# A change to a kernel

A Trainium2 kernel in raw Bass. Each change is traced through the code before it is run; then its result is given, and at the end why.

## The inputs

The reference program's inputs, by name, type and shape:

~~~text
x: float32 [4, 512, 512]
fside_BxS2xS2_0: float32 [4, 512, 512]
ctx_1024: float32 [4, 512, 256]
L0_ffn_gate_w: float32 [8, 512]
L0_ffn_w1: float32 [8, 512, 2048]
L0_ffn_b1: float32 [8, 2048]
L0_ffn_w2: float32 [8, 2048, 512]
L0_ffn_b2: float32 [8, 512]
~~~

## The kernel

This version passes the check below. Parts that the changes do not touch are left out, as marked.

~~~python
from contextlib import ExitStack
import concourse.bass as bass
from concourse import mybir
ALU = mybir.AluOpType
ACT = mybir.ActivationFunctionType
F32 = mybir.dt.float32
F32R = mybir.dt.float32r
BF16 = mybir.dt.bfloat16
U32 = mybir.dt.uint32
AX = mybir.AxisListType
ds = bass.ds
P = 128
QEPS = 1e-06
QMAX = 127.0
LN_EPS = 1e-05
ROUND = 12582912.0
EULER = 2.718281828459045
def xattn_ffn(
    nc: bass.Bass,
    x: bass.AP,
    gate_up: bass.AP,
    ctx_w: bass.AP,
# ... lines 23 to 27 left out
    out: bass.AP,
):
    B, T, D = x.shape
    O = gate_up.shape[1]
    I = ctx_w.shape[2]
    E, _, DFF = w1.shape
    TOPK = 2
    LANES = 2
    ROUNDS = B // LANES
    BY_ACT, BY_DVE = (), (0, 1)
    TT = T // P
    KD = D // P
    KI = I // P
    OT = O // P
    NT = B * TT
    FT = 4
    GROUPS = DFF // (FT * P)
    PAIRS = TOPK * GROUPS // 2
    assert O == 2 * I and T == 512 and D == 512 and OT == TT == KD == 4
    x_v = x.rearrange("b (p j) d -> b p j d", j=TT)
# ... lines 48 to 53 left out
    with ExitStack() as ctx:
        def sb(name, shape, dt=F32, stack=ctx):
            return stack.enter_context(nc.sbuf_tensor(name, shape, dt))
        def sem(name):
            return ctx.enter_context(nc.semaphore(name))
        def lanes(name):
            return [sem(f"{name}{q}") for q in range(LANES)]
        bank = [ctx.enter_context(nc.psum_tensor(f"bank{i}", [P, 512], F32)) for i in range(8)]
        res = sb("res", [P, NT, D])
        xt_hi = sb("xt_hi", [P, KD, B * T], F32R)
        xt_lo = sb("xt_lo", [P, KD, B * T], F32R)
        ident = sb("ident", [P, P])
# ... lines 66 to 91 left out
        early = ExitStack()
        def lane_sb(name, shape, dt=F32):
            return [sb(f"{name}{q}", shape, dt, early) for q in range(LANES)]
        wt = lane_sb("wt", [P, OT, D])
        cx = lane_sb("cx", [P, OT, I])
        xn = lane_sb("xn", [P, TT, D])
        xs = lane_sb("xs", [P, TT, D])
        ws = lane_sb("ws", [P, OT, D])
        xq = lane_sb("xq", [P, KD, T], BF16)
        wq = lane_sb("wq", [P, KD, O], BF16)
        av = lane_sb("av", [P, TT, I])
        wsc_row = lane_sb("wsc_row", [P, O])
        amax_x = lane_sb("amax_x", [P, D])
        amax_w = lane_sb("amax_w", [P, D])
        amax_c = lane_sb("amax_c", [P, I])
        stats = lane_sb("stats", [P, TT, 6])
        mv = lane_sb("mv", [P, TT, 2])
        var_e = lane_sb("var_e", [P, TT])
        rstd = lane_sb("rstd", [P, TT])
        nmr = lane_sb("nmr", [P, TT])
        cmax = lane_sb("cmax", [P, 2, KD])
        cclip = lane_sb("cclip", [P, 2, KD])
        crec = lane_sb("crec", [P, KD])
        ratio = lane_sb("ratio", [P, KD])
        sroot = lane_sb("sroot", [P, KD])
        smooth = lane_sb("smooth", [P, 2, KD])
        rmax = lane_sb("rmax", [P, 2, TT])
        scale = lane_sb("scale", [P, 2, TT])
        rscale = lane_sb("rscale", [P, 2, TT])
        early.close()
        raw1 = sb("raw1", [P, FT, KD, P])
# ... lines 123 to 132 left out
        own_wait = sem("own_wait")
        x_load = [sem(f"x_load{b}") for b in range(B)]
        wt_load = [sem(f"wt_load{b}") for b in range(B)]
        cx_load = [sem(f"cx_load{b}") for b in range(B)]
        gw_load = sem("gw_load")
        x_in, wt_in, cx_in = lanes("x_in"), lanes("wt_in"), lanes("cx_in")
        srow_ready, wmul_ready = lanes("srow_ready"), lanes("wmul_ready")
        a_ready, res_added = lanes("a_ready"), lanes("res_added")
        dve_link = sem("dve_link")
        pool_link = sem("pool_link")
        gwt_ps, gwt_ready = sem("gwt_ps"), sem("gwt_ready")
        var_ready, rstd_ready, nmr_ready = lanes("var_ready"), lanes("rstd_ready"), lanes("nmr_ready")
        xn_ready, xn2_ready = lanes("xn_ready"), lanes("xn2_ready")
# ... lines 146 to 152 left out
        xt_ps, wt_ps = lanes("xt_ps"), lanes("wt_ps")
        xq_ready, wq_ready = lanes("xq_ready"), lanes("wq_ready")
        wrow_ps, wrow_ready = lanes("wrow_ps"), lanes("wrow_ready")
        prod_ready = lanes("prod_ready")
# ... lines 157 to 161 left out
        logcol_ps, lsub_ready, lexp_ready = sem("logcol_ps"), sem("lsub_ready"), sem("lexp_ready")
        raw1_load = [sem(f"raw1_load{s}") for s in range(FT)]
        raw2_load = [sem(f"raw2_load{s}") for s in range(FT)]
        b1_load, b2_load = sem("b1_load"), sem("b2_load")
        b1_ps, b1_ready = sem("b1_ps"), sem("b1_ready")
        raw_in = sem("raw_in")
        w_hi_ready, w_ready = sem("w_hi_ready"), sem("w_ready")
        up_ready, hid_ready, h_ready = sem("up_ready"), sem("hid_ready"), sem("h_ready")
        y_ready, y_free = sem("y_ready"), sem("y_free")
        stored = sem("stored")
        MULS = 2 * OT
        up_bank, y_bank = bank[0:2], bank[4:8]
        STEPS = FT * B
        block = ctx.enter_context(nc.Block())
        @block.sync
        def _(sp):
            sp.dma_start(gw_rows[:, :], gate_w).then_inc(gw_load, 16)
            for r in range(ROUNDS):
                for q in range(LANES):
                    b = r * LANES + q
                    sp.dma_start(res[:, b * TT:(b + 1) * TT, :], x_v[b]).then_inc(x_load[b], 16)
                    if r:
                        sp.wait_ge(wmul_ready[q], MULS * (r - 1) + OT)
                    sp.dma_start(wt[q][:, :, :], wt_v[b]).then_inc(wt_load[b], 16)
                    if r:
                        sp.wait_ge(wmul_ready[q], MULS * r)
                    sp.dma_start(cx[q][:, :, :], cx_v[b]).then_inc(cx_load[b], 16)
                for q in range(LANES):
                    b = r * LANES + q
                    sp.wait_ge(x_load[b], 16)
                    sp.sem_inc(x_in[q], 1)
                    sp.wait_ge(wt_load[b], 16)
                    sp.sem_inc(wt_in[q], 1)
                    sp.wait_ge(cx_load[b], 16)
                    sp.sem_inc(cx_in[q], 1)
            sp.wait_ge(top_ready, 1)
            def value_of(k):
                return sp.value_load(top_i[0:1, k:k + 1], min_val=0, max_val=E - 1)
            expert = [value_of(0)]
            def load_unit(e, u, s):
                sp.dma_start(raw1[:, s, :, :], w1_v[ds(e, 1), ds(u, 1)].rearrange("e u p k f -> (e u p) k f")
                             ).then_inc(raw1_load[s], 16)
                sp.dma_start(raw2[:, s, :], w2_v[ds(e, 1), ds(u, 1)].rearrange("e u f d -> (e u f) d")
                             ).then_inc(raw2_load[s], 16)
            for s in range(FT):
                load_unit(expert[0], s, s)
# ... lines 208 to 214 left out
            for s in range(FT):
                sp.wait_ge(raw1_load[s], 16)
                sp.sem_inc(raw_in, 1)
                sp.wait_ge(raw2_load[s], 16)
                sp.sem_inc(raw_in, 1)
            for g in range(1, TOPK * GROUPS):
                for s in range(FT):
                    sp.wait_ge(w_ready, 2 * ((g - 1) * FT + s) + 2)
                    load_unit(expert[g // GROUPS], (g % GROUPS) * FT + s, s)
                    sp.wait_ge(raw1_load[s], 16 * (g + 1))
                    sp.sem_inc(raw_in, 1)
                    sp.wait_ge(raw2_load[s], 16 * (g + 1))
                    sp.sem_inc(raw_in, 1)
            before = TT + (TOPK * GROUPS - 1) * NT
# ... lines 229 to 236 left out
        def _(pool):
# ... lines 238 to 243 left out
            g.iota(iota8[:, :], pattern=[[1, E]], base=0, channel_multiplier=0,
                   allow_small_or_imprecise_dtypes=True)
            pool.wait_ge(pool_link, 1)
            g.affine_select(out=ident[:, :], in_=ident[:, :], compare_op=ALU.not_equal, fill=1.0, base=0,
                            pattern=[[-1, P]], channel_multiplier=1).then_inc(consts_ready, 1)
            def root(q, i, c, n):
                pool.wait_ge(ratio_ready[q], 2 * i + c)
                g.tensor_tensor(sroot[q][:, 0:n], ratio[q][:, 0:n], half[:, 0:n], ALU.pow).then_inc(root_ready[q], 1)
            def smooth_weight(q, i, c, src, n):
                pool.wait_ge(srow_ready[q], 2 * i + c)
                for j in range(OT):
                    g.tensor_tensor(ws[q][:, j, 0:n], src[q][:, j, :], wsc_row[q][:, 0:n], ALU.mult
                                    ).then_inc(wmul_ready[q], 1)
            def gate_up_product(q, i):
                for j in range(TT):
                    pool.wait_ge(silu_ready[q], TT * i + j + 1)
                    g.tensor_tensor(av[q][:, j, :], av[q][:, j, :], xn[q][:, j, I:O], ALU.mult
                                    ).then_inc(a_ready[q], 1)
            def add_residual(q, i):
                for j in range(TT):
                    pool.wait_ge(y_down[q], TT * i + j + 1)
                    pool.sem_inc(own_wait, 1)
                    r = res[:, ds((LANES * i + q) * TT + j, 1), :].rearrange("p o d -> p (o d)")
                    g.tensor_tensor(r, r, xs[q][:, j, :], ALU.add).then_inc(res_added[q], 1)
            def round_weight(q, i, c, n):
                pool.wait_ge(wscale_ready[q], 2 * i + c)
                pool.sem_inc(own_wait, 1)
                for j in range(OT):
                    v = ws[q][:, j, 0:n]
                    g.tensor_scalar(v, v, rscale[q][:, 1, j:j + 1], ROUND, ALU.mult, ALU.add
                                    ).then_inc(wr_ready[q], 1)
            def inv_std(q, i, c):
                pool.wait_ge(var_ready[q], 2 * i + c)
                g.tensor_tensor(rstd[q][:, :], var_e[q][:, :], neg_half[:, :], ALU.pow).then_inc(rstd_ready[q], 1)
            with pool.Fori(0, ROUNDS) as i:
                for q in range(LANES):
                    inv_std(q, i, 1)
                for q in range(LANES):
                    root(q, i, 1, KD)
                for q in range(LANES):
                    smooth_weight(q, i, 1, wt, D)
                for q in range(LANES):
                    round_weight(q, i, 1, D)
                for q in range(LANES):
                    gate_up_product(q, i)
                for q in range(LANES):
                    root(q, i, 2, KI)
                for q in range(LANES):
                    smooth_weight(q, i, 2, cx, I)
# ... lines 293 to 296 left out
                for q in range(LANES):
                    inv_std(q, i, 2)
            pool.wait_ge(lsub_ready, TOPK)
            g.tensor_tensor(lexp[:, :, :].rearrange("p k n -> p (k n)"), euler[:, :],
                            lsub[:, :, :].rearrange("p k n -> p (k n)"), ALU.pow).then_inc(lexp_ready, 1)
        @block.tensor
        def _(pe):
            t = nc.tensor
            def bk(q, k):
                return bank[4 * q + k]
            pe.wait_ge(consts_ready, 1)
            pe.wait_ge(gw_load, 16)
            for k in range(KD):
                last = t.transpose(bank[0][:, k * E:(k + 1) * E], gw_rows[:, k * P:(k + 1) * P], ident[0:E, 0:E])
            last.then_inc(gwt_ps, 1)
            def transpose_wmax(q, i):
                pe.wait_ge(amaxw_ready[q], i + 1)
                if q == 0:
                    pe.wait_ge(gwt_ready, 1)
                for k in range(KD):
                    last = t.transpose(bk(q, 0)[:, k * P:(k + 1) * P], amax_w[q][:, k * P:(k + 1) * P], ident[:, :])
                last.then_inc(amaxw_t[q], 1)
            def transpose_cmax(q, i):
                pe.wait_ge(amaxc_ready[q], i + 1)
                for k in range(KI):
                    last = t.transpose(bk(q, 1)[:, k * P:(k + 1) * P], amax_c[q][:, k * P:(k + 1) * P], ident[:, :])
                last.then_inc(amaxc_t[q], 1)
            def transpose_xmax(q, i, c, n, to):
                pe.wait_ge(amaxx_ready[q], 2 * i + c)
                for k in range(n):
                    last = t.transpose(bk(q, to)[:, k * P:(k + 1) * P], amax_x[q][:, k * P:(k + 1) * P], ident[:, :])
                last.then_inc(amaxx_t[q], 1)
            def spread(dst, col):
                return t.matmul(dst, col.to_broadcast([P, P]), ident[:, :], start=True, stop=True)
            def smooth_to_rows(q, i, c, n, to):
                pe.wait_ge(smooth_ready[q], 2 * i + c)
                for w in range(2):
                    b, o = to[w]
                    for k in range(n):
                        last = spread(bk(q, b)[:, o + k * P:o + (k + 1) * P], smooth[q][:, w, k:k + 1])
                    last.then_inc(smooth_rows[q], 1)
            def transpose_x(q, i, c, n, to):
                base = i * (KD + KI) + (c - 1) * KD
                for k in range(n):
                    for j in range(TT):
                        if k == 0:
                            pe.wait_ge(xr_ready[q], 2 * TT * i + TT * (c - 1) + j + 1)
                        last = t.transpose(bk(q, to[k])[:, j * P:(j + 1) * P], xs[q][:, j, k * P:(k + 1) * P],
                                           ident[:, :])
                    last.then_inc(xt_ps[q], 1)
                return base
            def transpose_w(q, i, c, n, to, free):
                for k in range(n):
                    if free is not None:
                        free(k)
                    for j in range(OT):
                        if k == 0:
                            pe.wait_ge(wr_ready[q], 2 * OT * i + OT * (c - 1) + j + 1)
                        last = t.transpose(bk(q, to[k])[:, j * P:(j + 1) * P], ws[q][:, j, k * P:(k + 1) * P],
                                           ident[:, :])
                    last.then_inc(wt_ps[q], 1)
            def scales_to_row(q, i, c, to):
                pe.wait_ge(wscale_ready[q], 2 * i + c)
                for j in range(OT):
                    last = spread(bk(q, to)[:, j * P:(j + 1) * P], scale[q][:, 1, j:j + 1])
                last.then_inc(wrow_ps[q], 1)
            NQ = KD + KI
            def product(q, i, c, n):
                done = NQ * i + (KD if c == 1 else NQ)
                pe.wait_ge(xq_ready[q], done)
                pe.wait_ge(wq_ready[q], done)
                pe.wait_ge(wrow_ready[q], 2 * i + c)
                for j in range(TT):
                    for k in range(n):
                        last = t.matmul(bk(q, j)[:, 0:O], xq[q][:, k, j * P:(j + 1) * P], wq[q][:, k, :],
                                        start=(k == 0), stop=(k == n - 1))
                    last.then_inc(prod_ready[q], 1)
            def transpose_xn2(q, i):
                for k in range(KD):
                    for j in range(TT):
                        if k == 0:
                            pe.wait_ge(xn2_ready[q], TT * i + j + 1)
                        last = t.transpose(bk(q, k)[:, j * P:(j + 1) * P], xn[q][:, j, k * P:(k + 1) * P],
                                           ident[:, :])
                    last.then_inc(xn2t_ps[q], 1)
            def router(q, i):
                pe.wait_ge(lo_ready[q], KD * i + KD)
                at = (LANES * i + q) * T
                n = 0
                for k in range(KD):
                    for a, v in ((gwt_hi, xt_hi), (gwt_hi, xt_lo), (gwt_lo, xt_hi)):
                        last = t.matmul(bk(q, 3)[0:E, :], a[:, k, :], v[:, k, ds(at, T)],
                                        start=(n == 0), stop=(n == 3 * KD - 1))
                        n += 1
                last.then_inc(logit_ps[q], 1)
            with pe.Fori(0, ROUNDS) as i:
# ... lines 393 to 400 left out
                for q in range(LANES):
                    pe.wait_ge(xq_ready[q], NQ * i + 1)
                    scales_to_row(q, i, 1, 0)
                    def free(k, q=q):
                        if k < KD - 1:
                            pe.wait_ge(xq_ready[q], NQ * i + k + 2)
                        else:
                            pe.wait_ge(wrow_ready[q], 2 * i + 1)
# ... lines 409 to 414 left out
                for q in range(LANES):
                    transpose_xmax(q, i, 2, KI, 0)
                for q in range(LANES):
                    smooth_to_rows(q, i, 2, KI, ((1, 0), (0, 0)))
                for q in range(LANES):
                    transpose_x(q, i, 2, KI, (2, 3))
                for q in range(LANES):
                    transpose_w(q, i, 2, KI, (0, 1), None)
                    pe.wait_ge(xq_ready[q], NQ * i + KD + 1)
                    scales_to_row(q, i, 2, 2)
                for q in range(LANES):
                    product(q, i, 2, KI)
                for q in range(LANES):
                    transpose_xn2(q, i)
                for q in range(LANES):
                    router(q, i)
            pe.wait_ge(sum_ready, 1)
            t.matmul(bank[1][:, 0:E], logit_sum[:, 0:1].to_broadcast([E, P]), ident[0:E, 0:E],
                     start=True, stop=True).then_inc(sumrow_ps, 1)
            for n in range(NT):
                last = t.transpose(bank[3][:, n * E:(n + 1) * E], logits_t[:, n * P:(n + 1) * P], ident[0:E, 0:E])
            last.then_inc(logcol_ps, 1)
            pe.wait_ge(b1_load, 16 * TOPK)
            t.transpose(bank[2][:, 0:TOPK * GROUPS * FT], b1_rows[:, :],
                        ident[0:TOPK * GROUPS * FT, 0:TOPK * GROUPS * FT]).then_inc(b1_ps, 1)
            def up(group, h, f, at):
                pe.wait_ge(w_ready, 2 * (group * FT + f) + 1)
                n = 0
                for k in range(KD):
                    for a, v in ((w1_hi, xt_hi), (w1_hi, xt_lo), (w1_lo, xt_hi)):
                        last = t.matmul(up_bank[f % 2][:, :], a[h][:, f, k, :], v[:, k, ds(at, T)],
                                        start=(n == 0), stop=(n == 3 * KD - 1))
                        n += 1
                last.then_inc(up_ready, 1)
            def down(group, h, f, b):
                pe.wait_ge(w_ready, 2 * (group * FT + f) + 2)
                pe.wait_ge(h_ready, group * STEPS + b * FT + f + 1)
                for j in range(TT):
# ... lines 453 to 455 left out
                    for a, v in ((h_hi, w2_hi), (h_hi, w2_lo), (h_lo, w2_hi)):
                        last = t.matmul(y_bank[j][:, :], a[f % 2][:, j * P:(j + 1) * P], v[h][:, f, :],
                                        start=(f == 0 and n == 0), stop=(f == FT - 1 and n == 2),
                                        skip_group_check=True)
                        n += 1
                    if f == FT - 1:
# ... lines 462 to 478 left out
            up(0, 0, 0, 0)
            with pe.Fori(0, PAIRS - 1) as p:
                pair_of_groups(p, False)
            pair_of_groups(PAIRS - 1, True)
        @block.scalar
        def _(act):
            s = nc.scalar
            def bk(q, k):
                return bank[4 * q + k]
            def normalise(q, i):
                act.wait_ge(nmr_ready[q], i + 1)
                act.sem_inc(own_wait, 1)
                b = LANES * i + q
                for j in range(TT):
                    s.activation(xn[q][:, j, :], res[:, ds(b * TT + j, 1), :].rearrange("p o d -> p (o d)"),
                                 ACT.Identity, bias=nmr[q][:, j:j + 1], scale=rstd[q][:, j:j + 1]
                                 ).then_inc(xn_ready[q], 1)
            def keep_smooth_row(q, i, c, n, frm):
                act.wait_ge(smooth_rows[q], 4 * i + 2 * c)
                s.copy(wsc_row[q][:, 0:n], bk(q, frm)[:, 0:n]).then_inc(srow_ready[q], 1)
            def round_x(q, i, c, n):
                act.wait_ge(xscale_ready[q], 2 * i + c)
                for j in range(TT):
                    v = xs[q][:, j, 0:n]
                    s.activation(v, v, ACT.Copy, bias=ROUND, scale=rscale[q][:, 0, j:j + 1]
                                 ).then_inc(xr_ready[q], 1)
            NQ = KD + KI
            def integers_x(q, i, c, n, frm):
                for k in range(n):
                    act.wait_ge(xt_ps[q], NQ * i + (c - 1) * KD + k + 1)
                    s.activation(xq[q][:, k, :], bk(q, frm[k])[:, :], ACT.Copy, bias=-ROUND).then_inc(xq_ready[q], 1)
            def integers_w(q, i, c, n, frm):
                for k in range(n):
                    act.wait_ge(wt_ps[q], NQ * i + (c - 1) * KD + k + 1)
                    s.activation(wq[q][:, k, :], bk(q, frm[k])[:, :], ACT.Copy, bias=-ROUND).then_inc(wq_ready[q], 1)
            def keep_scale_row(q, i, c, frm):
                act.wait_ge(wrow_ps[q], 2 * i + c)
                s.copy(wsc_row[q][:, :], bk(q, frm)[:, :]).then_inc(wrow_ready[q], 1)
            with act.Fori(0, ROUNDS) as i:
                for q in range(LANES):
                    normalise(q, i)
                for q in range(LANES):
                    keep_smooth_row(q, i, 1, D, 3)
                for q in range(LANES):
                    round_x(q, i, 1, D)
                for q in range(LANES):
                    integers_x(q, i, 1, KD, (0, 1, 2, 3))
                    keep_scale_row(q, i, 1, 0)
                for q in BY_ACT:
                    integers_w(q, i, 1, KD, (1, 2, 3, 0))
                for q in range(LANES):
                    for j in range(TT):
                        act.wait_ge(gu_ready[q], TT * i + j + 1)
                        s.activation(av[q][:, j, :], xn[q][:, j, 0:I], ACT.Silu).then_inc(silu_ready[q], 1)
                for q in range(LANES):
                    keep_smooth_row(q, i, 2, I, 0)
                for q in range(LANES):
                    round_x(q, i, 2, I)
                for q in range(LANES):
                    integers_x(q, i, 2, KI, (2, 3))
                    keep_scale_row(q, i, 2, 2)
                for q in BY_ACT:
                    integers_w(q, i, 2, KI, (0, 1))
                for q in range(LANES):
                    at = (LANES * i + q) * T
                    for k in range(KD):
                        act.wait_ge(xn2t_ps[q], KD * i + k + 1)
                        s.copy(xt_hi[:, k, ds(at, T)], bk(q, k)[:, :]).then_inc(hi_ready[q], 1)
                for q in range(LANES):
                    act.wait_ge(logit_ps[q], i + 1)
                    b = LANES * i + q
                    s.activation(logits_t[:, ds(b * T, T)], bk(q, 3)[0:E, :], ACT.Copy,
                                 accum_out=logit_part[:, ds(b, 1)]).then_inc(logit_ready[q], 1)
            def split_hi(n, w1_at, w2_at):
                act.wait_ge(raw_in, 2 * n + 1)
                s.copy(w1_at[1], w1_at[0]).then_inc(w_hi_ready, 1)
                act.wait_ge(raw_in, 2 * n + 2)
                s.copy(w2_at[1], w2_at[0]).then_inc(w_hi_ready, 1)
            for f in range(FT):
                split_hi(f, (raw1[:, f], w1_hi[0][:, f]), (raw2[:, f], w2_hi[0][:, f]))
                if f == 0:
                    act.wait_ge(b1_ps, 1)
                    s.copy(b1_col[:, :], bank[2][:, 0:TOPK * GROUPS * FT]).then_inc(b1_ready, 1)
                    act.wait_ge(b1_ready, 1)
            def pair_of_groups(p, final):
                for h in range(2):
                    group = 2 * p + h
                    with act.Fori(0, B) as b:
                        for f in range(FT):
                            act.wait_ge(up_ready, group * STEPS + b * FT + f + 1)
                            col = group * FT + f
                            bias = b1_col[:, ds(col, 1)]
                            s.activation(hid[f % 2][:, :], up_bank[f % 2][:, :], ACT.Gelu_apprx_tanh,
                                         bias=bias).then_inc(hid_ready, 1)
                            s.activation(h_hi[f % 2][:, :], up_bank[f % 2][:, :], ACT.Gelu_apprx_tanh,
                                         bias=bias).then_inc(hid_ready, 1)
                            nxt = 1 - h
                            if f == 2 and not (final and h):
                                n = (group + 1) * FT + b
                                act.wait_ge(raw_in, 2 * n + 2)
                                s.copy(w1_hi[nxt][:, ds(b, 1)], raw1[:, ds(b, 1)]).then_inc(w_hi_ready, 1)
                                s.copy(w2_hi[nxt][:, ds(b, 1)], raw2[:, ds(b, 1)]).then_inc(w_hi_ready, 1)
            with act.Fori(0, PAIRS - 1) as p:
                pair_of_groups(p, False)
            pair_of_groups(PAIRS - 1, True)
        @block.vector
        def _(dve):
            v = nc.vector
            def bk(q, k):
                return bank[4 * q + k]
            chain = [0, 0]
            def link(ins):
                chain[0] += 1
                ins.then_inc(dve_link, 1)
                dve.wait_ge(dve_link, chain[1] + chain[0])
            dve.wait_ge(gwt_ps, 1)
            g_ps = bank[0][:, 0:KD * E].rearrange("p (k e) -> p k e", e=E)
            link(v.tensor_copy(gwt_hi[:, :, :], g_ps))
            v.tensor_tensor(gwt_lo[:, :, :], g_ps, gwt_hi[:, :, :].bitcast(F32), ALU.subtract).then_inc(gwt_ready, 1)
            def moments(q, i, c):
                b = LANES * i + q
                dve.sem_inc(own_wait, 1)
                for j in range(TT):
                    if c == 2:
                        dve.wait_ge(res_added[q], TT * i + j + 1)
                        dve.sem_inc(own_wait, 1)
                    ins = v.bn_stats(stats[q][:, j, :], res[:, ds(b * TT + j, 1), :].rearrange("p o d -> p (o d)"))
                link(ins)
                dve.sem_inc(own_wait, 1)
                for j in range(TT):
                    ins = v.bn_aggr(mv[q][:, j, :], stats[q][:, j, :])
                link(ins)
                v.tensor_scalar(var_e[q][:, :], mv[q][:, :, 1], LN_EPS, None, ALU.add).then_inc(var_ready[q], 1)
            def neg_mean(q, i):
                dve.wait_ge(rstd_ready[q], 2 * i + 1)
                v.scalar_tensor_tensor(out=nmr[q][:, :], in0=mv[q][:, :, 0], scalar=-1.0, in1=rstd[q][:, :],
                                       op0=ALU.mult, op1=ALU.mult).then_inc(nmr_ready[q], 1)
            def abs_max(dst, src, eng_axis=AX.X):
                return v.tensor_reduce(dst, src, eng_axis, ALU.max, apply_absolute_value=True)
            def smoothing(q, i, c, n, act_bank):
                dve.wait_ge(amaxx_t[q], 2 * i + c)
                link(v.tensor_reduce(cmax[q][:, 0, 0:n],
                                     bk(q, act_bank)[:, 0:n * P].rearrange("p (k t) -> p k t", t=P), AX.X, ALU.max))
                link(v.tensor_scalar(cclip[q][:, :, 0:n], cmax[q][:, :, 0:n], QEPS, None, ALU.max))
                link(v.reciprocal(crec[q][:, 0:n], cclip[q][:, 1, 0:n]))
                v.tensor_tensor(ratio[q][:, 0:n], cclip[q][:, 0, 0:n], crec[q][:, 0:n], ALU.mult
                                ).then_inc(ratio_ready[q], 1)
            def inverse(q, i, c, n):
                dve.wait_ge(root_ready[q], 2 * i + c)
                link(v.tensor_scalar(smooth[q][:, 1, 0:n], sroot[q][:, 0:n], QEPS, None, ALU.max))
                v.reciprocal(smooth[q][:, 0, 0:n], smooth[q][:, 1, 0:n]).then_inc(smooth_ready[q], 1)
            def row_scales(q, m, w, n, ready):
                link(abs_max(rmax[q][:, w, :], m[q][:, :, 0:n]))
                link(v.tensor_scalar(scale[q][:, w, :], rmax[q][:, w, :], QEPS, 1.0 / QMAX, ALU.max, ALU.mult))
                v.reciprocal(rscale[q][:, w, :], scale[q][:, w, :]).then_inc(ready[q], 1)
            def smooth_x(q, i, c, n, src, frm):
                dve.wait_ge(smooth_rows[q], 4 * i + 2 * c - 1)
                row = bk(q, frm)[:, 0:n].rearrange("p (o n) -> p o n", o=1).to_broadcast([P, TT, n])
                link(v.tensor_tensor(xs[q][:, :, 0:n], src[q][:, :, :], row, ALU.mult))
                row_scales(q, xs, 0, n, xscale_ready)
            def scale_w(q, i, c, n):
                dve.wait_ge(wmul_ready[q], MULS * i + OT * c)
                row_scales(q, ws, 1, n, wscale_ready)
            def amax_ctx(q, i):
                dve.wait_ge(cx_in[q], i + 1)
                v.tensor_reduce(amax_c[q][:, :], cx[q][:, :, :].rearrange("p j d -> p d j"), AX.X, ALU.max,
                                apply_absolute_value=True).then_inc(amaxc_ready[q], 1)
            NQ = KD + KI
            def integers_w(q, i, c, n, frm):
                for k in range(n):
                    dve.wait_ge(wt_ps[q], NQ * i + (c - 1) * KD + k + 1)
                    v.tensor_scalar(wq[q][:, k, :], bk(q, frm[k])[:, :], -ROUND, None, ALU.add
                                    ).then_inc(wq_ready[q], 1)
            def dequant(q, i, c, dst, ready):
                dve.wait_ge(wrow_ready[q], 2 * i + c)
                for j in range(TT):
                    dve.wait_ge(prod_ready[q], 2 * TT * i + TT * (c - 1) + j + 1)
                    ins = v.scalar_tensor_tensor(out=dst[:, j, :], in0=bk(q, j)[:, :],
                                                 scalar=scale[q][:, 0, j:j + 1], in1=wsc_row[q][:, :],
                                                 op0=ALU.mult, op1=ALU.mult)
                    ins.then_inc(ready, 1)
            with dve.Fori(0, ROUNDS) as i:
                chain[:] = [0, LINKS * i + 1]
                for q in range(LANES):
                    dve.wait_ge(x_in[q], i + 1)
                    moments(q, i, 1)
                for q in range(LANES):
                    dve.wait_ge(wt_in[q], i + 1)
                    v.tensor_reduce(amax_w[q][:, :], wt[q][:, :, :].rearrange("p j d -> p d j"), AX.X, ALU.max,
                                    apply_absolute_value=True).then_inc(amaxw_ready[q], 1)
                    neg_mean(q, i)
                for q in range(LANES):
                    dve.wait_ge(xn_ready[q], TT * i + TT)
                    v.tensor_reduce(amax_x[q][:, :], xn[q][:, :, :].rearrange("p j d -> p d j"), AX.X, ALU.max,
                                    apply_absolute_value=True).then_inc(amaxx_ready[q], 1)
                    dve.wait_ge(amaxw_t[q], i + 1)
                    v.tensor_reduce(cmax[q][:, 1, :], bk(q, 0)[:, :].rearrange("p (k t) -> p k t", t=P),
                                    AX.X, ALU.max)
                for q in range(LANES):
                    smoothing(q, i, 1, KD, 2)
                for q in range(LANES):
                    inverse(q, i, 1, KD)
                amax_ctx(0, i)
                for q in range(LANES):
                    smooth_x(q, i, 1, D, xn, 2)
                for q in range(LANES):
                    scale_w(q, i, 1, D)
                amax_ctx(1, i)
                for q in BY_DVE:
                    integers_w(q, i, 1, KD, (1, 2, 3, 0))
                for q in range(LANES):
                    dequant(q, i, 1, xn[q], gu_ready[q])
                for q in range(LANES):
                    dve.wait_ge(amaxc_t[q], i + 1)
                    v.tensor_reduce(cmax[q][:, 1, 0:KI], bk(q, 1)[:, 0:I].rearrange("p (k t) -> p k t", t=P),
                                    AX.X, ALU.max)
                    dve.wait_ge(a_ready[q], TT * i + TT)
                    v.tensor_reduce(amax_x[q][:, 0:I], av[q][:, :, :].rearrange("p j d -> p d j"), AX.X, ALU.max,
                                    apply_absolute_value=True).then_inc(amaxx_ready[q], 1)
                for q in range(LANES):
                    smoothing(q, i, 2, KI, 0)
                for q in range(LANES):
                    inverse(q, i, 2, KI)
                for q in range(LANES):
                    smooth_x(q, i, 2, I, av, 1)
                for q in range(LANES):
                    scale_w(q, i, 2, I)
                for q in BY_DVE:
                    integers_w(q, i, 2, KI, (0, 1))
                for q in range(LANES):
                    dequant(q, i, 2, xs[q], y_down[q])
                for q in range(LANES):
                    moments(q, i, 2)
                for q in range(LANES):
                    dve.wait_ge(rstd_ready[q], 2 * i + 2)
                    for j in range(TT):
                        v.tensor_scalar(xn[q][:, j, :], res[:, ds((LANES * i + q) * TT + j, 1), :]
                                        .rearrange("p o d -> p (o d)"), mv[q][:, j, 0:1], rstd[q][:, j:j + 1],
                                        ALU.subtract, ALU.mult).then_inc(xn2_ready[q], 1)
                for q in range(LANES):
                    at = (LANES * i + q) * T
                    for k in range(KD):
                        dve.wait_ge(hi_ready[q], KD * i + k + 1)
                        v.tensor_tensor(xt_lo[:, k, ds(at, T)], bk(q, k)[:, :],
                                        xt_hi[:, k, ds(at, T)].bitcast(F32), ALU.subtract
                                        ).then_inc(lo_ready[q], 1)
                assert chain[0] == LINKS, chain[0]
            chain[:] = [0, LINKS * ROUNDS + 1]
            for q in range(LANES):
                dve.wait_ge(logit_ready[q], ROUNDS)
            v.tensor_reduce(logit_sum[:, :], logit_part[:, :], AX.X, ALU.add).then_inc(sum_ready, 1)
            dve.wait_ge(sumrow_ps, 1)
            link(v.tensor_copy(sum_row[:, :], bank[1][:, 0:E]))
            link(v.max(top_v[:, :], sum_row[:, :]))
            v.max_index(top_i[:, :], top_v[:, :], sum_row[:, :]).then_inc(top_ready, 1)
            dve.wait_ge(top_ready, 1)
            link(v.tensor_copy(top_f[:, :], top_i[:, :]))
            for k in range(TOPK):
                link(v.tensor_scalar(onehot[:, k, :], iota8[:, :], top_f[:, k:k + 1], None, ALU.is_equal))
            dve.wait_ge(logcol_ps, 1)
            cols = bank[3][:, 0:NT * E].rearrange("p (n e) -> p n e", e=E)
            for k in range(TOPK):
                link(v.tensor_tensor(picked[:, :, :], cols,
# ... lines 742 to 746 left out
            def split_lo(n, w1_at, w2_at):
                dve.wait_ge(w_hi_ready, 2 * n + 1)
                v.tensor_tensor(w1_at[2], w1_at[0], w1_at[1].bitcast(F32), ALU.subtract).then_inc(w_ready, 1)
                dve.wait_ge(w_hi_ready, 2 * n + 2)
                v.tensor_tensor(w2_at[2], w2_at[0], w2_at[1].bitcast(F32), ALU.subtract).then_inc(w_ready, 1)
# ... lines 752 to 801 left out
LINKS = 44
_INS = ["x", "fside_BxS2xS2_0", "ctx_1024", "L0_ffn_gate_w", "L0_ffn_w1", "L0_ffn_b1", "L0_ffn_w2", "L0_ffn_b2"]
_OUT = (4, 512, 512)
def kernel(**inputs):
# ... lines 806 to 810 left out
    for name in _INS:
        a = np.ascontiguousarray(inputs[name])
        arrays[f"in_{name}"] = a
        args.append(nc.dram_tensor(f"in_{name}", a.shape, mybir.dt.from_np(a.dtype), kind="ExternalInput").ap())
    args.append(nc.dram_tensor("out_x", _OUT, F32, kind="ExternalOutput").ap())
# ... lines 816 to 819 left out
~~~

## The check

Each version is built for the chip and then run in the instruction-level simulator with its race detector on. The run must end, and the outputs must be finite and agree with the reference within bounds. A version can fail by a data race, a semaphore race, a deadlock, NaN or inf, wrong values, a read of memory that it has not written, or a refusal by the build. The simulator fills memory that was never written with NaN and refuses most reads of bytes that still belong to an earlier tile. The race detector takes semaphore waits and drains, with what follows from them, as order. Queue order serves between TensorE's matmuls and transposes, except in the row-tile case below; on another engine it does not order a compute instruction's write after an earlier compute instruction's read, whatever the distance. It also counts as data races, when nothing orders them, two engines on one PSUM bank and 32-partition quadrant, reads included; two matmuls from different row tiles of one tiling mode into one bank and quadrant; and two Pool instructions in which different Q7 cores both read or both write the same 16 partitions, the cores being counted from each operand's start partition. A wait on an engine's compute instruction covers its earlier compute instructions. Most reads of SBUF or PSUM bytes last written under another tensor's name are refused, padding included.

## Change 1, to the kernel above

~~~diff
--- before.py
+++ after.py
@@ -35,6 +35,8 @@
     LANES = 2
     ROUNDS = B // LANES
     BY_ACT, BY_DVE = (), (0, 1)
+    WARM = 0
+    NORM_ACT, NORM_DVE = (0,), (1,)
     TT = T // P
     KD = D // P
     KI = I // P
@@ -108,6 +110,7 @@
         mv = lane_sb("mv", [P, TT, 2])
         var_e = lane_sb("var_e", [P, TT])
         rstd = lane_sb("rstd", [P, TT])
+        nmean = lane_sb("nmean", [P, TT])
         nmr = lane_sb("nmr", [P, TT])
         cmax = lane_sb("cmax", [P, 2, KD])
         cclip = lane_sb("cclip", [P, 2, KD])
@@ -180,20 +183,20 @@
                 for q in range(LANES):
                     b = r * LANES + q
                     sp.dma_start(res[:, b * TT:(b + 1) * TT, :], x_v[b]).then_inc(x_load[b], 16)
+                for q in range(LANES):
+                    b = r * LANES + q
                     if r:
                         sp.wait_ge(wmul_ready[q], MULS * (r - 1) + OT)
                     sp.dma_start(wt[q][:, :, :], wt_v[b]).then_inc(wt_load[b], 16)
+                for q in range(LANES):
+                    b = r * LANES + q
                     if r:
                         sp.wait_ge(wmul_ready[q], MULS * r)
                     sp.dma_start(cx[q][:, :, :], cx_v[b]).then_inc(cx_load[b], 16)
-                for q in range(LANES):
-                    b = r * LANES + q
-                    sp.wait_ge(x_load[b], 16)
-                    sp.sem_inc(x_in[q], 1)
-                    sp.wait_ge(wt_load[b], 16)
-                    sp.sem_inc(wt_in[q], 1)
-                    sp.wait_ge(cx_load[b], 16)
-                    sp.sem_inc(cx_in[q], 1)
+                for load, ready in ((x_load, x_in), (wt_load, wt_in), (cx_load, cx_in)):
+                    for q in range(LANES):
+                        sp.wait_ge(load[r * LANES + q], 16)
+                        sp.sem_inc(ready[q], 1)
             sp.wait_ge(top_ready, 1)
             def value_of(k):
                 return sp.value_load(top_i[0:1, k:k + 1], min_val=0, max_val=E - 1)
@@ -275,6 +278,8 @@
             def inv_std(q, i, c):
                 pool.wait_ge(var_ready[q], 2 * i + c)
                 g.tensor_tensor(rstd[q][:, :], var_e[q][:, :], neg_half[:, :], ALU.pow).then_inc(rstd_ready[q], 1)
+                pool.wait_ge(rstd_ready[q], 2 * i + c)
+                g.tensor_tensor(nmr[q][:, :], nmean[q][:, :], rstd[q][:, :], ALU.mult).then_inc(nmr_ready[q], 1)
             with pool.Fori(0, ROUNDS) as i:
                 for q in range(LANES):
                     inv_std(q, i, 1)
@@ -434,6 +439,8 @@
             for n in range(NT):
                 last = t.transpose(bank[3][:, n * E:(n + 1) * E], logits_t[:, n * P:(n + 1) * P], ident[0:E, 0:E])
             last.then_inc(logcol_ps, 1)
+            for n in range(WARM):
+                t.matmul(bank[0][:, :], xt_hi[:, 0, 0:P], xt_hi[:, 0, 0:T], start=True, stop=True)
             pe.wait_ge(b1_load, 16 * TOPK)
             t.transpose(bank[2][:, 0:TOPK * GROUPS * FT], b1_rows[:, :],
                         ident[0:TOPK * GROUPS * FT, 0:TOPK * GROUPS * FT]).then_inc(b1_ps, 1)
@@ -485,14 +492,14 @@
             s = nc.scalar
             def bk(q, k):
                 return bank[4 * q + k]
-            def normalise(q, i):
-                act.wait_ge(nmr_ready[q], i + 1)
+            def normalise(q, i, c, ready):
+                act.wait_ge(nmr_ready[q], 2 * i + c)
                 act.sem_inc(own_wait, 1)
                 b = LANES * i + q
                 for j in range(TT):
                     s.activation(xn[q][:, j, :], res[:, ds(b * TT + j, 1), :].rearrange("p o d -> p (o d)"),
                                  ACT.Identity, bias=nmr[q][:, j:j + 1], scale=rstd[q][:, j:j + 1]
-                                 ).then_inc(xn_ready[q], 1)
+                                 ).then_inc(ready[q], 1)
             def keep_smooth_row(q, i, c, n, frm):
                 act.wait_ge(smooth_rows[q], 4 * i + 2 * c)
                 s.copy(wsc_row[q][:, 0:n], bk(q, frm)[:, 0:n]).then_inc(srow_ready[q], 1)
@@ -516,7 +523,7 @@
                 s.copy(wsc_row[q][:, :], bk(q, frm)[:, :]).then_inc(wrow_ready[q], 1)
             with act.Fori(0, ROUNDS) as i:
                 for q in range(LANES):
-                    normalise(q, i)
+                    normalise(q, i, 1, xn_ready)
                 for q in range(LANES):
                     keep_smooth_row(q, i, 1, D, 3)
                 for q in range(LANES):
@@ -539,6 +546,8 @@
                     keep_scale_row(q, i, 2, 2)
                 for q in BY_ACT:
                     integers_w(q, i, 2, KI, (0, 1))
+                for q in NORM_ACT:
+                    normalise(q, i, 2, xn2_ready)
                 for q in range(LANES):
                     at = (LANES * i + q) * T
                     for k in range(KD):
@@ -550,9 +559,9 @@
                     s.activation(logits_t[:, ds(b * T, T)], bk(q, 3)[0:E, :], ACT.Copy,
                                  accum_out=logit_part[:, ds(b, 1)]).then_inc(logit_ready[q], 1)
             def split_hi(n, w1_at, w2_at):
-                act.wait_ge(raw_in, 2 * n + 1)
+                act.wait_ge(raw1_load[n], 16)
                 s.copy(w1_at[1], w1_at[0]).then_inc(w_hi_ready, 1)
-                act.wait_ge(raw_in, 2 * n + 2)
+                act.wait_ge(raw2_load[n], 16)
                 s.copy(w2_at[1], w2_at[0]).then_inc(w_hi_ready, 1)
             for f in range(FT):
                 split_hi(f, (raw1[:, f], w1_hi[0][:, f]), (raw2[:, f], w2_hi[0][:, f]))
@@ -608,11 +617,8 @@
                 for j in range(TT):
                     ins = v.bn_aggr(mv[q][:, j, :], stats[q][:, j, :])
                 link(ins)
+                v.tensor_scalar(nmean[q][:, :], mv[q][:, :, 0], -1.0, None, ALU.mult)
                 v.tensor_scalar(var_e[q][:, :], mv[q][:, :, 1], LN_EPS, None, ALU.add).then_inc(var_ready[q], 1)
-            def neg_mean(q, i):
-                dve.wait_ge(rstd_ready[q], 2 * i + 1)
-                v.scalar_tensor_tensor(out=nmr[q][:, :], in0=mv[q][:, :, 0], scalar=-1.0, in1=rstd[q][:, :],
-                                       op0=ALU.mult, op1=ALU.mult).then_inc(nmr_ready[q], 1)
             def abs_max(dst, src, eng_axis=AX.X):
                 return v.tensor_reduce(dst, src, eng_axis, ALU.max, apply_absolute_value=True)
             def smoothing(q, i, c, n, act_bank):
@@ -666,7 +672,6 @@
                     dve.wait_ge(wt_in[q], i + 1)
                     v.tensor_reduce(amax_w[q][:, :], wt[q][:, :, :].rearrange("p j d -> p d j"), AX.X, ALU.max,
                                     apply_absolute_value=True).then_inc(amaxw_ready[q], 1)
-                    neg_mean(q, i)
                 for q in range(LANES):
                     dve.wait_ge(xn_ready[q], TT * i + TT)
                     v.tensor_reduce(amax_x[q][:, :], xn[q][:, :, :].rearrange("p j d -> p d j"), AX.X, ALU.max,
@@ -709,7 +714,7 @@
                     dequant(q, i, 2, xs[q], y_down[q])
                 for q in range(LANES):
                     moments(q, i, 2)
-                for q in range(LANES):
+                for q in NORM_DVE:
                     dve.wait_ge(rstd_ready[q], 2 * i + 2)
                     for j in range(TT):
                         v.tensor_scalar(xn[q][:, j, :], res[:, ds((LANES * i + q) * TT + j, 1), :]
~~~

### Trace

**Step 1. Hunks in diff order.**
- Constants: `WARM = 0`, `NORM_ACT = (0,)`, `NORM_DVE = (1,)`.
- New SBUF buffers `nmean0`, `nmean1`, shape [P, 4] fp32, 16 bytes per partition each, allocated in `early`.
- SP: per round, loads go out as x, x, wt, wt, cx, cx; `x_in`, `wt_in`, `cx_in` are raised in that order.
- Pool `inv_std`: a wait on its own `rstd_ready`, then `nmr = nmean * rstd`, raising `nmr_ready`, now twice per round.
- PE: a loop of `WARM` matmuls.
- ACT: `normalise` takes `c` and `ready`, waits for `2 * i + c`, and runs for lane 0 with c = 2, raising `xn2_ready[0]`.
- ACT `split_hi`: waits on `raw1_load[n]` and `raw2_load[n]` instead of `raw_in`.
- DVE `moments`: writes `nmean`; `neg_mean` and its call go; the final normalise covers lane 1 only.

**Step 2. SP order.** B = 4 and LANES = 2 give ROUNDS = 2. Round 0 has no waits before its six loads, then waits each load semaphore to 16. In round 1 the x loads of batches 2 and 3 go first, into `res` slots that round 0 does not use. `wt` waits for `wmul_ready[q]` >= 4 and `cx` for >= 8; Pool reaches both in round 0 using only round 0 inputs. Could SP be blocked on something that needs `x_in` = 2? Both values arrive with `x_in` at 1, so there is no cycle. Each load semaphore has one DMA.

**Step 3. WARM.** `range(0)` emits nothing, so bank 0 is untouched.

**Step 4. Reads of nmean and rstd on Pool.** DVE runs `link(ins)` after `bn_aggr`, so `mv` is complete before `v.tensor_scalar(nmean...)`. The next instruction, writing `var_e`, raises `var_ready`; a wait on it covers the earlier `nmean` write. Pool's `pool.wait_ge(var_ready[q], 2 * i + c)` therefore orders its `nmean` read. `pool.wait_ge(rstd_ready[q], 2 * i + c)` orders its own rstd write before the read. The operands are all SBUF fp32 [128, 4] starting at partition 0, so each core stays on its own 16 partitions. The Trainium skill (GPSIMD Engine Reference) says elementwise work has core k on partitions 16k to 16k+15, and no PSUM is involved.

**Step 5. Semaphore counts.** `nmr_ready[q]` rises by Pool only: 1, 2 in round 0 and 3, 4 in round 1. ACT waits for 1, 2, 3, 4 on lane 0 and for 1, 3 on lane 1. `xn2_ready[0]` is raised by ACT only, four per round, and `xn2_ready[1]` by DVE only; PE's `TT * i + j + 1` matches. Neither `neg_mean` nor the new write used `link`, so the 44 count stands.

**Step 6. ACT normalise with c = 2, lane 0.** It reads `res`, written by Pool's `add_residual`. The residual adds are waited by DVE through `res_added`, DVE raises `var_ready`, and Pool then raises `nmr_ready`, so the read is ordered. It overwrites `xn[0]`, last read by Silu on ACT and by Pool's product. Both lie upstream of `a_ready`, the DVE reductions, and `y_down`, hence upstream of `nmr_ready`. PE then transposes into lane 0 banks; DVE's `dequant` reads of those banks precede `y_down`, which is upstream too. These accesses hold.

**Step 7. split_hi.** n runs 0 to 3. `raw1_load[n]` reaches 16 from group 0's load alone; the second load into slot s waits for `w_ready`, which follows `w_hi_ready`, which follows ACT's wait. No later increment can meet it. DVE's `split_lo` inherits the load through `w_hi_ready`.

**Step 8. Overwriting nmean: c = 1 to c = 2.** DVE writes `nmean[q]` again in `moments(q, 0, 2)`. Before it, DVE waited `xn_ready[q]` >= 4, and ACT raised that only after `nmr_ready[q]` >= 1. Pool's first read is complete for both lanes.

**Step 9. Overwriting nmean: c = 2 to the next round, lane 0.** Pool's second product raises `nmr_ready[0]` = 2. ACT's `normalise(0, 0, 2, ...)` waits on it, raises `xn2_ready[0]`, PE raises `xn2t_ps[0]`, ACT copies and raises `hi_ready[0]`, and DVE waits for that before `xt_lo`. DVE's round 1 write to `nmean[0]` follows.

**Step 10. The same for lane 1.** Does anything wait for `nmr_ready[1]` = 2? `NORM_ACT` is `(0,)`, so ACT's next lane 1 wait is 3, in round 1. DVE's lane 1 normalise waits `dve.wait_ge(rstd_ready[q], 2 * i + 2)`, which the `pow` meets, one instruction before `g.tensor_tensor(nmr[q][:, :], nmean[q][:, :], rstd[q][:, :], ALU.mult)`. DVE's remaining round 0 waits are `hi_ready[0]` and `hi_ready[1]`. The lane 1 chain starts from DVE's own `xn2_ready[1]`. The lane 0 chain covers Pool only up to lane 0's product, and lane 1's instructions come after that on Pool.

In round 1 DVE waits `x_in[0]`, runs `moments(0, 1, 1)`, waits `x_in[1]` and runs `moments(1, 1, 1)`, whose other waits are on `dve_link`. SP's `x_in` depends on `wmul_ready` up to 8, earlier in Pool's program than `inv_std(q, 0, 2)`. So DVE's round 1 write `v.tensor_scalar(nmean[q][:, :], ...)` for q = 1 and Pool's round 0 read of `nmean1` have no path between them. The left-out Pool lines 293 to 296 stand before `inv_std(q, i, 2)` and cannot order what follows it. The gap in time is wide, but the detector takes waits, not elapsed time.

**Step 11. Neighbours of that race.** `rstd[1]` is rewritten by Pool in round 1 after `pool.wait_ge(rstd_ready[0], 3)`, a wait on a Pool instruction later than the old read, so that is ordered. `nmr[1]` is rewritten behind the same wait. After the last round, Pool's write of `nmr[1]` also has no waiter before `top_ready`, and `early.close()` frees those bytes. Whether a later tensor covers them depends on left-out allocations, so this stays open.

**Step 12. Forecast.** The lane 1 `nmean` write against Pool's unwaited read is unordered on every schedule, from round 0 to round 1. No deadlock, count error or illegal operand precedes it. The expected failure is a data race on `nmean1`, with values likely correct.

Verdict before the run: it fails with a data race (chance of passing: 6 in 100).

### Result

The version failed with a data race.

~~~text
RaceCondition: Single-core race (core 0)
WRITE(nmean1) without proper synchronization with prior op READ(nmean1) which is Pool instruction #72, but this WRITE is only synchronized with Pool instructions through #71.
Prior Instruction I-819 :  PL TensorTensor wait:S[rstd_ready1]>=R[Pool_tmp_696] out=[dt.float32@nmr1_set:[[4, 128], [1, 4]]] in=[dt.float32@nmean1_set:[[4, 128], [1, 4]], dt.float32@rstd1_set:[[4, 128], [1, 4]]] op=AluOpType.mult  update:S[nmr_ready1]++1
Current Instruction I-3380 : DVE TensorScalarPtr wait:S[dve_link]>=R[DVE_tmp_3377] out=[dt.float32@nmean1_set:[[4, 128], [1, 4]]] in=[dt.float32@mv1_set:[[8, 128], [2, 4]], -1] op0=AluOpType.mult reverse0=False op1=AluOpType.bypass reverse1=False apply_transpose=False is_tensor_scalar_addr=False is_scalar_tensor_tensor=False is_tensor_tensor_scan=False negate_second_output=False 
~~~

## Trying a fix

Step 10 found this fault: Pool instruction #72, I-819, reads `nmean1`, while the DVE write I-3380 is synchronized only through #71, the `pow` that raises `rstd_ready[1]`. Lane 1's DVE normalise must wait for `nmr_ready[1]`, raised by the product itself; that count covers both Pool instructions.

~~~diff
--- before.py
+++ after.py
@@ -716,5 +716,5 @@
                     moments(q, i, 2)
                 for q in NORM_DVE:
-                    dve.wait_ge(rstd_ready[q], 2 * i + 2)
+                    dve.wait_ge(nmr_ready[q], 2 * i + 2)
                     for j in range(TT):
                         v.tensor_scalar(xn[q][:, j, :], res[:, ds((LANES * i + q) * TT + j, 1), :]
~~~

Pool raises `nmr_ready[1]` to 2 and 4 at the second product of each round, so DVE's next `nmean1` write follows the read. The product needs nothing later from DVE, so no deadlock arises. The last wait also puts Pool's final `nmr1` write before `top_ready`, which closes step 11's open point. The remaining risk is a second fault, in left-out lines or in the new `split_hi` waits, that the early stop hid. Chance of passing: 89 in 100.

The patched version passed the check.

The check found no race or other fault in the patched version, which was not run on a chip. The patch cures the fault. DVE's lane 1 normalise reads `rstd`, not `nmr`, so it gives up only its overlap with Pool's multiply. The "must" in the try is too strong: a wait for the same count anywhere between the `var_ready[1]` that lets Pool reach the product and DVE's next write of `nmean1` would also remove this race. Naming #71 as the `pow` rests on the code's order, not the message. The new `split_hi` waits passed only together with the rest.

## Why change 1 failed

The rule that decides, that the detector takes waits as order, is in the check's text. Before the change the `pow` was Pool's last instruction in `inv_std`, so the `rstd_ready` wait covered its read of `var_e`.

On a chip the missing order is real: the Trainium skill's architecture overview says engines synchronize only through semaphores. Whether DVE could overtake so short a read, with the `hi_ready` copies in between, is not run.

The trace in hindsight. The forecast was right, and step 10 decided it. Step 9 for lane 0 agrees with a message that names lane 1 only.

Step 11 left open whether the last write of `nmr[1]` meets later tensors; it rests on left-out allocations, and a run that stopped at the first race does not settle it. The patched version orders that write in any case, since DVE waits for `nmr_ready[1]` = 4 in the last round, before it raises `top_ready`.

To carry over. When a compute instruction that reads a buffer is added behind one that already raises a semaphore, check for each lane that whoever next overwrites the buffer is ordered after the added instruction, by a wait for its own semaphore, for a later compute instruction or an explicit drain on its engine, or for something that follows from any of these. A wait for the earlier instruction alone does not cover it.
